# A change to a kernel

A Trainium2 kernel in Tile for eight cores. Each change is traced through the code before it is run; then its result is given, and at the end why.

## The inputs

From the reference program:

~~~python
kernel_name = 'mk_sandwich_d1_jaxref_r8_d74506'
~~~

The reference program's inputs, by name, type and shape, before any split over the cores:

~~~text
L0_attn_x: bfloat16 [16, 256, 128]
L0_attn_w_qkv: bfloat16 [384, 128]
L0_attn_b_qkv: bfloat16 [384]
L0_attn_w_o: bfloat16 [128, 128]
L0_attn_b_o: bfloat16 [128]
L0_ffn_Wqkv: bfloat16 [384, 128]
L0_ffn_bqkv: bfloat16 [384]
L0_ffn_Wo: bfloat16 [128, 128]
L0_ffn_bo: bfloat16 [128]
L0_ffn_g1: bfloat16 [128]
L0_ffn_be1: bfloat16 [128]
L0_ffn_g2: bfloat16 [128]
L0_ffn_be2: bfloat16 [128]
L0_ffn_Wg: bfloat16 [8, 128]
L0_ffn_W1: bfloat16 [8, 128, 512]
L0_ffn_b1: bfloat16 [8, 512]
L0_ffn_W2: bfloat16 [8, 512, 128]
L0_ffn_b2: bfloat16 [8, 128]
~~~

## The kernel

This version passes the check below. Lines that stand in the diff are not repeated here, as marked.

~~~python
from contextlib import ExitStack
import ml_dtypes
import numpy as np
import concourse.bass as bass
import concourse.tile as tile
from concourse import mybir
from concourse.kernels.custom_comms.mesh import tile_mesh_allgather_device, tile_mesh_alltoall_device
F32 = mybir.dt.float32
BF16 = mybir.dt.bfloat16
F16 = mybir.dt.float16
ALU = mybir.AluOpType
AF = mybir.ActivationFunctionType
AX = mybir.AxisListType
EPS = 1e-5
GROUPS = [list(range(8))]
LN_EXP_SET = 6
CAP = 64
def input_shard_spec():
    return {"L0_attn_x": (("core_a", "core_b", "hbm"), None, None)}
def _consts():
    p = np.arange(128)
    eye = np.eye(128)
    pos = p % 8
    bf = np.zeros((128, 7, 128), np.float32)
    bf[:, 0] = eye
    bf[:, 1] = eye - 1.0 / 128
    bf[:, 2] = p[:, None] < p[None, :]
    bf[:, 3] = 1.0
    for r in range(8):
        bf[r, 4] = pos == r
        bf[r, 5] = -30000.0 * (pos != r)
# ... lines 32 to 38 stand in the diff
        f32[:, 128 + k] = (p % 32) // 8 == k
        f32[:, 132 + k] = p + 128 * k
    f32[:, 136:152] = np.tile(float(CAP) * np.arange(8), 2)[None, :]
    f32[:, 152:168] = np.tile(8.0 - np.arange(8), 2)[None, :]
    h = np.zeros((128, 512 + 256), np.float16)
    h[:, :512] = np.arange(512)[None, :]
    h[:, 512:640] = eye
    h[:, 640:768] = 1.0
    return bf.astype(ml_dtypes.bfloat16), f32, h
def kernel(tc: tile.TileContext, ins: dict, outs: list) -> None:
    nc = tc.nc
    out = outs[0]
    x = ins["L0_attn_x"]
    cb_np, cf_np, ch_np = _consts()
    cb_d = nc.inline_tensor(cb_np, name="cb")
    cf_d = nc.inline_tensor(cf_np, name="cf")
    ch_d = nc.inline_tensor(ch_np, name="ch")
    V, A, G, T = nc.vector, nc.scalar, nc.gpsimd, nc.tensor
    with (
        tc.tile_pool(name="const", bufs=1) as cp,
        tc.tile_pool(name="work", bufs=1) as wk,
        tc.tile_pool(name="rot", bufs=3) as rot,
        tc.tile_pool(name="psa", bufs=2, space=bass.MemoryType.PSUM) as psa,
        tc.tile_pool(name="psp", bufs=1, space=bass.MemoryType.PSUM) as psp,
        ExitStack() as st1,
    ):
        A.add_instruction(
            mybir.InstLoadActFuncSet(
                name=nc.get_next_instruction_name(), engine=mybir.EngineType.Activation,
                act_func_set_id=LN_EXP_SET, ins=[], outs=[],
            )
        )
        psb = st1.enter_context(tc.tile_pool(name="psb", bufs=2, space=bass.MemoryType.PSUM))
        def acc(dt=F32, n=512):
            return psa.tile([128, n], dt, name="acc", tag="acc")
        def bank(which, dt=F32, n=512):
            return psp.tile([128, n], dt, name=which, tag=which)
        def wt(shape, dt, name):
            return wk.tile(shape, dt, name=name)
        x0 = wt([128, 4, 128], BF16, "x0")
        for s in range(2):
            (nc.sync, nc.scalar)[s].dma_start(
                out=x0[64 * s : 64 * s + 64, :, :].rearrange("p b d -> p (b d)"),
                in_=x[s].rearrange("(n b) d -> n (b d)", b=4),
            )
        cb = cp.tile([128, cb_np.shape[1]], BF16, name="cb")
# ... lines 85 to 90 stand in the diff
        nc.sync.dma_start(out=brow[0:3, :], in_=ins["L0_attn_b_qkv"][:].rearrange("(t p) -> t p", p=128))
        cf = cp.tile([128, cf_np.shape[1]], F32, name="cf")
        G.dma_start(out=cf[:], in_=cf_d[:, :])
        wo1 = cp.tile([128, 128], BF16, name="wo1")
        nc.sync.dma_start(out=wo1[:], in_=ins["L0_attn_w_o"][:, :])
        nc.sync.dma_start(out=cb[:, 256:], in_=cb_d[:, 256:])
        nc.sync.dma_start(out=brow[3:6, :], in_=ins["L0_ffn_bqkv"][:].rearrange("(t p) -> t p", p=128))
        for k, nm in enumerate(("L0_attn_b_o", "L0_ffn_bo", "L0_ffn_g1", "L0_ffn_be1")):
            nc.sync.dma_start(out=brow[6 + k : 7 + k, :], in_=ins[nm][:].unsqueeze(0))
        wq2 = cp.tile([128, 3, 128], BF16, name="wq2")
        nc.sync.dma_start(out=wq2[:], in_=ins["L0_ffn_Wqkv"][:, :].rearrange("(t p) d -> p t d", p=128))
        wo2 = cp.tile([128, 128], BF16, name="wo2")
        nc.sync.dma_start(out=wo2[:], in_=ins["L0_ffn_Wo"][:, :])
        wg = cp.tile([8, 128], BF16, name="wg")
        nc.sync.dma_start(out=wg[:], in_=ins["L0_ffn_Wg"][:, :])
        gb = cp.tile([128, 4, 128], BF16, name="gb")
        for k, nm in enumerate(("L0_ffn_g1", "L0_ffn_be1", "L0_ffn_g2", "L0_ffn_be2")):
            nc.sync.dma_start(out=gb[:, k, :], in_=ins[nm][:].partition_broadcast(128))
        ch = cp.tile([128, ch_np.shape[1]], F16, name="ch")
        nc.sync.dma_start(out=ch[:], in_=ch_d[:, :])
        iota, ident16, ones16 = ch[:, 0:512], ch[:, 512:640], ch[:, 640:768]
        b1p = cp.tile([128, 4, 128], BF16, name="b1p")
        G.memset(b1p[:], 0.0)
        nc.sync.dma_start(out=b1p[0:8, :, :], in_=ins["L0_ffn_b1"][:, :].rearrange("(k e) (c f) -> (e c) k f", e=2, c=4))
        b2b = cp.tile([128, 4, 128], BF16, name="b2b")
        b2v = ins["L0_ffn_b2"][:, :].rearrange("(k e) d -> e k d", e=2)
        for e in range(2):
            nc.sync.dma_start(out=b2b[64 * e : 64 * e + 64, :, :], in_=b2v[e].partition_broadcast(64))
        w1 = cp.tile([128, 8, 512], BF16, name="w1")
        nc.sync.dma_start(out=w1[:], in_=ins["L0_ffn_W1"][:, :, :].rearrange("e d f -> d e f"))
        w2 = cp.tile([128, 32, 128], BF16, name="w2")
# ... lines 122 to 139 stand in the diff
            )
        a32 = wt([128, 4, 128], F32, "a32")
        a16 = wt([128, 4, 128], BF16, "a16")
        alo = wt([128, 4, 128], BF16, "alo")
        mv, rs = stats(x0, 4, "ln0")
        for b in range(4):
            norm(V, a16[:, b, :], x0[:, b, :], mv, rs, b)
        pt = acc(BF16, 1024)
        for b in range(4):
            T.transpose(pt[:, 128 * b : 128 * b + 128], a16[:, b, :], ident)
        aT = wt([128, 2, 4, 64], BF16, "aT")
        for s in range(2):
            (V.tensor_copy if s == 0 else A.copy)(
                out=aT[:, s], in_=pt[:, 0:512].rearrange("p (b s n) -> p s b n", b=4, s=2)[:, s],
            )
        aT = aT[:].rearrange("p s b t -> p (s b t)")
        def transpose_w(w, name):
            pt = acc(BF16, 1024)
            for t in range(3):
                T.transpose(pt[:, 128 * t : 128 * t + 128], w[:, t, :], ident)
            o = cp.tile([128, 3, 128], BF16, name=name)
            V.tensor_copy(out=o[:].rearrange("p t e -> p (t e)"), in_=pt[:, 0:384])
            return o
        wq1T = transpose_w(wq1, "wq1T")
        pb = acc(BF16, 1024)
        T.transpose(pb[:, 0:3], brow[0:3, :], ident[0:3, 0:3])
        bc1 = cp.tile([128, 3], F32, name="bc1")
        V.tensor_copy(out=bc1[:], in_=pb[:, 0:3])
        kT = wt([128, 512], BF16, "kT")
        qb = wt([128, 512], BF16, "qb")
        q4 = wt([128, 4, 512], BF16, "q4")
        vA = wt([128, 4, 16, 9], BF16, "vA")
        G.memset(vA[:, :, :, 8:9], 1.0)
        for s in range(2):
            cs = slice(256 * s, 256 * s + 256)
            pq = acc()
            T.matmul(pq[:, 0:256], lhsT=wq1T[:, 0, :], rhs=aT[:, cs], start=True, stop=True)
            pk = acc()
            T.matmul(pk[:, 0:256], lhsT=wq1T[:, 1, :], rhs=aT[:, cs], start=True, stop=True)
            V.tensor_scalar(out=qb[:, cs], in0=pq[:, 0:256], scalar1=bc1[:, 0:1], scalar2=None, op0=ALU.add)
            A.activation(out=kT[:, cs], in_=pk[:, 0:256], func=AF.Identity, bias=bc1[:, 1:2])
            for k in range(4):
                V.tensor_scalar(out=q4[:, k, cs], in0=qb[:, cs], scalar1=cf[:, 128 + k : 129 + k], scalar2=None, op0=ALU.mult)
            pv = acc()
            for m in range(2):
# ... lines 185 to 279 stand in the diff
                tc, x1[:].rearrange("p b d -> p (b d)"), x1s[:].rearrange("p b d -> p (b d)"),
# ... lines 281 to 328 stand in the diff
            q2 = wt([128, 4, 256], BF16, "q2%d" % g)
            G.memset(q2[:], 0.0)
            v2 = wt([128, 2, 4, 33], BF16, "v2%d" % g)
# ... lines 332 to 339 stand in the diff
            c32 = wt([128, 2, 128], F32, N("c32"))
            clo = wt([128, 2, 128], BF16, N("clo"))
            for b in range(2):
                norm(V, c16[:, b, :], x1[:, b, :], mv, rs, b)
# ... lines 344 to 446 stand in the diff
            for b in range(2):
# ... lines 448 to 460 stand in the diff
            DT = wt([128, 4, 256], BF16, N("DT"))
# ... lines 462 to 471 stand in the diff
                    for c in range(4):
                        o = 256 * e2 + 64 * c
                        T.matmul(
# ... lines 475 to 505 stand in the diff
            for b in range(2):
                V.tensor_scalar(out=z4[:, b, :], in0=z4[:, b, :], scalar1=mv[:, b, 0:1], scalar2=None, op0=ALU.subtract)
            fin = wt([128, 2, 128], BF16, N("fin"))
            for b in range(2):
                V.scalar_tensor_tensor(out=fin[:, b, :], in0=z4[:, b, :], scalar=rs[:, b : b + 1], in1=x1[:, b, :], op0=ALU.mult, op1=ALU.add)
            return fin
        def gather(g, fin):
            al = wt([128, 8, 256], BF16, "al%d" % g)
            tile_mesh_allgather_device(tc, al[:], fin[:].rearrange("p b d -> p (b d)"), "R p f -> S p R f", replica_groups=GROUPS)
# ... lines 515 to 523 stand in the diff
~~~

## The check

Each version is built for the chip and then run in the instruction-level simulator with its race detector on. The run must end, and the outputs must be finite and agree with the reference within bounds. A version can fail by a data race, a semaphore race, a deadlock, NaN or inf, wrong values, a read of memory that it has not written, or a refusal by the build. The simulator fills memory that was never written with NaN and refuses most reads of bytes that still belong to an earlier tile. Tile gives a tile its slot at its first write; tiles of one tag take their slots in the order in which the code first writes them, while other ready work may be reordered; a deadlock over slots is found when the kernel is built.

## Change 1, to the kernel above

~~~diff
--- before.py
+++ after.py
@@ -32,7 +32,9 @@
     blk = np.zeros((128, 8, 64), np.float32)
     for r in range(8):
         blk[r, r] = 1.0
-    bf = np.concatenate([bf.reshape(128, -1), blk.reshape(128, -1)], 1)
+    base = np.zeros((128, 2, 8), np.float32)
+    base[0] = float(CAP) * np.arange(8)
+    bf = np.concatenate([bf.reshape(128, -1), blk.reshape(128, -1), base.reshape(128, -1)], 1)
     f32 = np.zeros((128, 128 + 4 + 4 + 16 + 16), np.float32)
     f32[:, 0:128] = eye - 1.0 / 128
     for k in range(4):
@@ -85,6 +87,7 @@
         nc.sync.dma_start(out=cb[:, 0:256], in_=cb_d[:, 0:256])
         ident, cen, tri, ones_b, mskl, mskr = (cb[:, 128 * k : 128 * k + 128] for k in range(6))
         blk = cb[:, 896 : 896 + 512]
+        base16 = cb[:, 1408:1424]
         wq1 = cp.tile([128, 3, 128], BF16, name="wq1")
         nc.scalar.dma_start(out=wq1[:], in_=ins["L0_attn_w_qkv"][:, :].rearrange("(t p) d -> p t d", p=128))
         brow = cp.tile([12, 128], BF16, name="brow")
@@ -122,18 +125,23 @@
         nc.sync.dma_start(out=w2[:], in_=ins["L0_ffn_W2"][:, :, :].rearrange("e (c p) d -> p (e c) d", p=128))
         epsc = cp.tile([128, 1], F32, name="epsc")
         V.memset(epsc[:], EPS)
-        def stats(src, n, name):
+        def moments(src, n, name):
             st = wt([128, n, 6], F32, name + "_st")
             mv = wt([128, n, 2], F32, name + "_mv")
-            ln = wt([128, n], F32, name + "_ln")
-            rs = wt([128, n], F32, name + "_rs")
             for b in range(n):
                 V.bn_stats(out=st[:, b, :], in_=src[:, b, :])
             for b in range(n):
                 V.bn_aggr(out=mv[:, b, :], in_=st[:, b, :])
+            return mv
+        def rstd(mv, n, name):
+            ln = wt([128, n], F32, name + "_ln")
+            rs = wt([128, n], F32, name + "_rs")
             A.activation(out=ln[:], in_=mv[:, :, 1], func=AF.Ln, bias=epsc[:])
             A.activation(out=rs[:], in_=ln[:], func=AF.Exp, scale=-0.5)
-            return mv, rs
+            return rs
+        def stats(src, n, name):
+            mv = moments(src, n, name)
+            return mv, rstd(mv, n, name)
         def norm(eng, dst, src, mv, rs, b):
             eng.tensor_scalar(
                 out=dst, in0=src, scalar1=mv[:, b, 0:1], scalar2=rs[:, b : b + 1], op0=ALU.subtract, op1=ALU.mult
@@ -185,95 +193,78 @@
                 t = 2 * s + m
                 T.matmul(pv[:, 128 * m : 128 * m + 128], lhsT=aT[:, 128 * t : 128 * t + 128], rhs=wq1T[:, 2, :], start=True, stop=True)
             V.tensor_copy(out=vA[:, 2 * s : 2 * s + 2, :, 0:8], in_=pv[:, 0:256].rearrange("p (t h c) -> p t h c", t=2, h=16))
-        pb = acc(BF16, 1024)
-        T.transpose(pb[:, 0:12], brow[:], ident[0:12, 0:12])
-        bc = cp.tile([128, 12], F32, name="bc")
-        V.tensor_copy(out=bc[:, 0:10], in_=pb[:, 0:10])
-        bcb = cp.tile([128, 12], BF16, name="bcb")
-        V.tensor_copy(out=bcb[:, 0:10], in_=pb[:, 0:10])
-        pw = acc()
-        T.matmul(pw[:, 0:128], lhsT=wo1[:], rhs=cen, start=True, stop=True)
-        wo1T = cp.tile([128, 128], BF16, name="wo1T")
-        V.tensor_copy(out=wo1T[:], in_=pw[:, 0:128])
-        bo1p = cp.tile([128, 128], BF16, name="bo1p")
-        G.memset(bo1p[:], 0.0)
-        pw = acc()
-        T.matmul(pw[0:1, 0:128], lhsT=bcb[:, 2:3], rhs=wo1T[:], start=True, stop=False)
-        T.matmul(pw[0:1, 0:128], lhsT=bcb[:, 6:7], rhs=cen, start=False, stop=True)
-        V.tensor_copy(out=bo1p[0:1, :], in_=pw[0:1, 0:128])
         for b in range(4):
             norm(G, a32[:, b, :], x0[:, b, :], mv, rs, b)
             G.tensor_tensor(out=alo[:, b, :], in0=a32[:, b, :], in1=a16[:, b, :], op=ALU.subtract)
         SC1 = float(1.0 / np.sqrt(np.float32(128)))
         SC2 = float(1.0 / np.sqrt(32.0))
-        ahead = {}
-        def attention1(g):
-            hT = wt([128, 256], BF16, "hT%d" % g)
-            po = bank("po")
-            pov = po[:, 0:288].rearrange("p (h c) -> p h c", h=32)
-            pr = acc() if g == 0 else bank("pr")
+        sct = {}
+        steps = [(s, ip, m) for s in range(2) for ip in range(2) for m in range(2)]
+        def scores(n):
+            g, (s, ip, m) = n // 8, steps[n % 8]
+            sc = sct[n] = psb.tile([128, 1024], F32, name="sc", tag="big")
+            for i2 in range(2):
+                i = 2 * ip + i2
+                T.matmul(
+                    sc[:, 512 * i2 : 512 * i2 + 512].rearrange("p (j l) -> p j l", j=4),
+                    lhsT=kT[32 * i : 32 * i + 32, 256 * s + 128 * m : 256 * s + 128 * m + 128],
+                    rhs=q4[32 * i : 32 * i + 32, :, 256 * s + 128 * g : 256 * s + 128 * g + 128],
+                    start=True, stop=True, tile_position=(32 * i, 0),
+                )
+        hTs, pos = {}, {}
+        def heads(g, s):
+            po = pos.pop((g, s))
+            pov = po[:, 0:144].rearrange("p (h c) -> p h c", h=16)
+            rc = wt([128, 16], F32, "rc%d%d" % (g, s))
+            V.reciprocal(out=rc[:], in_=pov[:, :, 8])
+            hd = wt([128, 16, 8], BF16, "hd%d%d" % (g, s))
+            V.tensor_tensor(out=hd[:], in0=pov[:, :, 0:8], in1=rc[:].unsqueeze(2).to_broadcast([128, 16, 8]), op=ALU.mult)
+            pt = acc(BF16, 1024)
+            T.transpose(pt[:, 0:128], hd[:].rearrange("p h c -> p (h c)"), ident)
+            V.tensor_copy(
+                out=hTs[g][:].rearrange("p (b s n) -> p s b n", b=2, s=2)[:, s],
+                in_=pt[:, 0:128].rearrange("p (b n) -> p b n", b=2),
+            )
+        def step(n):
+            g, (s, ip, m) = n // 8, steps[n % 8]
+            if n % 8 == 0:
+                hTs[g] = wt([128, 256], BF16, "hT%d" % g)
+            if (ip, m) == (0, 0):
+                pos[g, s] = bank("po%d" % s)
+            e = rot.tile([128, 8, 128], BF16, name="ex", tag="ex")
+            A.activation(out=e[:].rearrange("p j l -> p (j l)"), in_=sct.pop(n)[:], func=AF.Exp, scale=SC1)
+            if n + 2 < 16:
+                scores(n + 2)
+            pov = pos[g, s][:, 0:144].rearrange("p (h c) -> p h c", h=16)
+            for ij in range(8):
+                h = 8 * ip + ij
+                T.matmul(
+                    pov[:, h, :], lhsT=e[:, ij, :], rhs=vA[:, 2 * s + m, h, :],
+                    start=(ip == 0 and m == 0 and ij == 0), stop=(m == 1), skip_group_check=True,
+                )
+        prs, x1ss, lns = {}, {}, {}
+        def residual(g):
+            pr = prs[g] = bank("po0")
             prv = pr[:, 0:256].rearrange("p (b d) -> p b d", b=2)
-            steps = [(s, ip, m) for s in range(2) for ip in range(2) for m in range(2)]
-            sct = {}
-            def scores(t):
-                s, ip, m = steps[t]
-                sc = sct[t] = psb.tile([128, 1024], F32, name="sc", tag="big")
-                for i2 in range(2):
-                    i = 2 * ip + i2
-                    T.matmul(
-                        sc[:, 512 * i2 : 512 * i2 + 512].rearrange("p (j l) -> p j l", j=4),
-                        lhsT=kT[32 * i : 32 * i + 32, 256 * s + 128 * m : 256 * s + 128 * m + 128],
-                        rhs=q4[32 * i : 32 * i + 32, :, 256 * s + 128 * g : 256 * s + 128 * g + 128],
-                        start=True, stop=True, tile_position=(32 * i, 0),
-                    )
-            if g == 0:
-                scores(0)
-                scores(1)
-            else:
-                sct.update(ahead)
-            for t, (s, ip, m) in enumerate(steps):
-                e = rot.tile([128, 8, 128], BF16, name="ex", tag="ex")
-                A.activation(out=e[:].rearrange("p j l -> p (j l)"), in_=sct[t][:], func=AF.Exp, scale=SC1)
-                if t + 2 < 8:
-                    scores(t + 2)
-                elif g == 0:
-                    g = 1
-                    sct, keep = {}, sct
-                    scores(t - 6)
-                    ahead.update(sct)
-                    g, sct = 0, keep
-                for ij in range(8):
-                    h = 8 * ip + ij
-                    T.matmul(
-                        pov[:, 16 * s + h, :], lhsT=e[:, ij, :], rhs=vA[:, 2 * s + m, h, :],
-                        start=(t == 0 and ij == 0), stop=(m == 1), skip_group_check=True,
-                    )
             for b in range(2):
                 T.matmul(prv[:, b, :], lhsT=ident, rhs=a16[:, 2 * g + b, :], start=(b == 0), stop=False, skip_group_check=True)
                 T.matmul(prv[:, b, :], lhsT=ident, rhs=alo[:, 2 * g + b, :], start=False, stop=False, skip_group_check=True)
                 T.matmul(prv[:, b, :], lhsT=ones_b, rhs=bo1p[:], start=False, stop=False, skip_group_check=True)
-            rc = wt([128, 32], F32, "rc%d" % g)
-            V.reciprocal(out=rc[:], in_=pov[:, :, 8])
-            hd = wt([128, 32, 8], BF16, "hd%d" % g)
-            V.tensor_tensor(out=hd[:], in0=pov[:, :, 0:8], in1=rc[:].unsqueeze(2).to_broadcast([128, 32, 8]), op=ALU.mult)
-            pt = acc(BF16, 1024)
-            for s in range(2):
-                T.transpose(pt[:, 128 * s : 128 * s + 128], hd[:, 16 * s : 16 * s + 16, :].rearrange("p h c -> p (h c)"), ident)
-            V.tensor_copy(
-                out=hT[:].rearrange("p (b s n) -> p s b n", b=2, s=2),
-                in_=pt[:, 0:256].rearrange("p (s b n) -> p s b n", s=2, b=2),
-            )
+        def project(g):
+            prv = prs[g][:, 0:256].rearrange("p (b d) -> p b d", b=2)
             for b in range(2):
                 T.matmul(
-                    prv[:, b, :], lhsT=hT[:, 128 * b : 128 * b + 128], rhs=wo1T[:], start=False, stop=True, skip_group_check=True
+                    prv[:, b, :], lhsT=hTs[g][:, 128 * b : 128 * b + 128], rhs=wo1T[:], start=False, stop=True, skip_group_check=True
                 )
-            mv, rs = stats(prv, 2, "ln1%d" % g)
-            x1s = wt([128, 2, 128], F32, "x1s%d" % g)
+            lns[g] = moments(prv, 2, "ln1%d" % g)
+        def finish1(g):
+            prv = prs[g][:, 0:256].rearrange("p (b d) -> p b d", b=2)
+            rs = rstd(lns[g], 2, "ln1%d" % g)
+            x1s = x1ss[g] = wt([128, 2, 128], F32, "x1s%d" % g)
             for b in range(2):
                 V.scalar_tensor_tensor(
                     out=x1s[:, b, :], in0=prv[:, b, :], scalar=rs[:, b : b + 1], in1=x0[:, 2 * g + b, :], op0=ALU.mult, op1=ALU.add
                 )
-            return x1s
         def exchange(g, x1s):
             x1 = wt([128, 2, 128], F32, "x1%d" % g)
             tile_mesh_alltoall_device(
@@ -281,48 +272,66 @@
                 pattern="R (s S a) f -> S (R s a) f", sizes={"S": 8, "R": 8, "s": 2, "a": 8}, replica_groups=GROUPS,
             )
             return x1
-        x1s0 = attention1(0)
-        x1_0 = exchange(0, x1s0)
-        wq2T = transpose_w(wq2, "wq2T")
-        pb = acc(BF16, 1024)
-        T.transpose(pb[:, 0:128], wo2[:], ident)
-        T.transpose(pb[:, 128:136], wg[:], ident[0:8, 0:8])
-        wo2T = cp.tile([128, 128], BF16, name="wo2T")
-        V.tensor_copy(out=wo2T[:], in_=pb[:, 0:128])
-        wgT = cp.tile([128, 8], BF16, name="wgT")
-        V.tensor_copy(out=wgT[:], in_=pb[:, 128:136])
-        bo2p = cp.tile([128, 128], BF16, name="bo2p")
+        def cpt(shape, dt, name):
+            return cp.tile(shape, dt, name=name)
+        bc, bcb = cpt([128, 12], F32, "bc"), cpt([128, 12], BF16, "bcb")
+        wo1T, wq2T, wo2T = cpt([128, 128], BF16, "wo1T"), cpt([128, 3, 128], BF16, "wq2T"), cpt([128, 128], BF16, "wo2T")
+        wgT, wgp, bo2c = cpt([128, 8], BF16, "wgT"), cpt([128, 8], F32, "wgp"), cpt([128, 1], F32, "bo2c")
+        bo1p, bo2p = cpt([128, 128], BF16, "bo1p"), cpt([128, 128], BF16, "bo2p")
+        gch, gcl, goh, gol = (cpt([128, 8], BF16, n) for n in ("gch", "gcl", "goh", "gol"))
+        colb, lc = cpt([128, 2, 128], BF16, "colb"), cpt([128, 8], F32, "lc")
+        G.memset(bo1p[:], 0.0)
         G.memset(bo2p[:], 0.0)
-        pw = acc()
-        T.matmul(pw[0:1, 0:128], lhsT=bcb[:, 5:6], rhs=wo2T[:], start=True, stop=False)
-        T.matmul(pw[0:1, 0:128], lhsT=bcb[:, 7:8], rhs=ident, start=False, stop=True)
-        V.tensor_copy(out=bo2p[0:1, :], in_=pw[0:1, 0:128])
-        wgp = cp.tile([128, 8], F32, name="wgp")
-        V.tensor_scalar(out=wgp[:], in0=wgT[:], scalar1=bc[:, 8:9], scalar2=None, op0=ALU.mult)
-        pw = acc()
-        T.matmul(pw[:, 0:8], lhsT=cf[:, 0:128], rhs=wgp[:], start=True, stop=True)
-        def split(src, name):
-            hi = cp.tile([128, 8], BF16, name=name + "h")
-            lo = cp.tile([128, 8], BF16, name=name + "l")
-            V.tensor_copy(out=hi[:], in_=src)
-            V.tensor_tensor(out=lo[:], in0=src, in1=hi[:], op=ALU.subtract)
-            return hi, lo
-        gch, gcl = split(pw[:, 0:8], "gc")
-        pw = acc()
-        T.matmul(pw[:, 0:8], lhsT=wo2[:], rhs=gch[:], start=True, stop=False)
-        T.matmul(pw[:, 0:8], lhsT=wo2[:], rhs=gcl[:], start=False, stop=True)
-        goh, gol = split(pw[:, 0:8], "go")
-        colb = cp.tile([128, 2, 128], BF16, name="colb")
-        pw = acc()
-        T.matmul(pw[:, 0:1], lhsT=wo2T[:], rhs=bcb[:, 5:6], start=True, stop=True)
-        bo2c = cp.tile([128, 1], F32, name="bo2c")
-        V.tensor_tensor(out=bo2c[:], in0=pw[:, 0:1], in1=bc[:, 7:8], op=ALU.add)
-        V.tensor_copy(out=colb[:, 0, :], in_=bo2c[:].to_broadcast([128, 128]))
-        V.tensor_copy(out=colb[:, 1, :], in_=bc[:, 9:10].to_broadcast([128, 128]))
-        pw = acc()
-        T.matmul(pw[:, 0:8], lhsT=colb[:, 1, :], rhs=wgT[:], start=True, stop=True)
-        lc = cp.tile([128, 2, 8], F32, name="lc")
-        V.tensor_copy(out=lc[:], in_=pw[:, 0:8].unsqueeze(1).to_broadcast([128, 2, 8]))
+        def prep():
+            pb = acc(BF16, 1024)
+            T.transpose(pb[:, 0:12], brow[:], ident[0:12, 0:12])
+            pw = acc()
+            T.matmul(pw[:, 0:128], lhsT=wo1[:], rhs=cen, start=True, stop=True)
+            V.tensor_copy(out=bc[:, 0:10], in_=pb[:, 0:10])
+            V.tensor_copy(out=bcb[:, 0:10], in_=pb[:, 0:10])
+            V.tensor_copy(out=wo1T[:], in_=pw[:, 0:128])
+            yield
+            pw = acc()
+            T.matmul(pw[0:1, 0:128], lhsT=bcb[:, 2:3], rhs=wo1T[:], start=True, stop=False)
+            T.matmul(pw[0:1, 0:128], lhsT=bcb[:, 6:7], rhs=cen, start=False, stop=True)
+            V.tensor_copy(out=bo1p[0:1, :], in_=pw[0:1, 0:128])
+            yield
+            pt = acc(BF16, 1024)
+            for t in range(3):
+                T.transpose(pt[:, 128 * t : 128 * t + 128], wq2[:, t, :], ident)
+            V.tensor_copy(out=wq2T[:].rearrange("p t e -> p (t e)"), in_=pt[:, 0:384])
+            yield
+            pb = acc(BF16, 1024)
+            T.transpose(pb[:, 0:128], wo2[:], ident)
+            T.transpose(pb[:, 128:136], wg[:], ident[0:8, 0:8])
+            V.tensor_copy(out=wo2T[:], in_=pb[:, 0:128])
+            V.tensor_copy(out=wgT[:], in_=pb[:, 128:136])
+            V.tensor_scalar(out=wgp[:], in0=wgT[:], scalar1=bc[:, 8:9], scalar2=None, op0=ALU.mult)
+            V.tensor_copy(out=colb[:, 1, :], in_=bc[:, 9:10].to_broadcast([128, 128]))
+            yield
+            pw = acc()
+            T.matmul(pw[:, 0:8], lhsT=cf[:, 0:128], rhs=wgp[:], start=True, stop=True)
+            V.tensor_copy(out=gch[:], in_=pw[:, 0:8])
+            V.tensor_tensor(out=gcl[:], in0=pw[:, 0:8], in1=gch[:], op=ALU.subtract)
+            yield
+            pw = acc()
+            T.matmul(pw[0:1, 0:128], lhsT=bcb[:, 5:6], rhs=wo2T[:], start=True, stop=False)
+            T.matmul(pw[0:1, 0:128], lhsT=bcb[:, 7:8], rhs=ident, start=False, stop=True)
+            V.tensor_copy(out=bo2p[0:1, :], in_=pw[0:1, 0:128])
+            pw = acc()
+            T.matmul(pw[:, 0:1], lhsT=wo2T[:], rhs=bcb[:, 5:6], start=True, stop=True)
+            V.tensor_tensor(out=bo2c[:], in0=pw[:, 0:1], in1=bc[:, 7:8], op=ALU.add)
+            V.tensor_copy(out=colb[:, 0, :], in_=bo2c[:].to_broadcast([128, 128]))
+            yield
+            pw = acc()
+            T.matmul(pw[:, 0:8], lhsT=wo2[:], rhs=gch[:], start=True, stop=False)
+            T.matmul(pw[:, 0:8], lhsT=wo2[:], rhs=gcl[:], start=False, stop=True)
+            V.tensor_copy(out=goh[:], in_=pw[:, 0:8])
+            V.tensor_tensor(out=gol[:], in0=pw[:, 0:8], in1=goh[:], op=ALU.subtract)
+            pw = acc()
+            T.matmul(pw[:, 0:8], lhsT=colb[:, 1, :], rhs=wgT[:], start=True, stop=True)
+            V.tensor_copy(out=lc[:], in_=pw[:, 0:8])
+            yield
         g1b, be1b, g2b, be2b = (gb[:, k, :] for k in range(4))
         q2s, v2s = [], []
         for g in range(2):
@@ -332,8 +341,42 @@
             G.memset(v2[:, :, :, 32:33], 1.0)
             q2s.append(q2)
             v2s.append(v2)
+        x1 = [None, None]
+        pieces = prep()
+        ET = mybir.EngineType
+        with tc.manual_schedule(engines={ET.PE, ET.Activation, ET.DVE}):
+            scores(0)
+            scores(1)
+            for n in range(16):
+                step(n)
+                if n == 4:
+                    heads(0, 0)
+                elif n == 6:
+                    residual(0)
+                elif n == 8:
+                    heads(0, 1)
+                    project(0)
+                elif n == 11:
+                    finish1(0)
+                    x1[0] = exchange(0, x1ss[0])
+                elif n == 13:
+                    heads(1, 0)
+                elif n == 14:
+                    residual(1)
+                if n not in (4, 6, 8, 9):
+                    next(pieces, None)
+            heads(1, 1)
+            project(1)
+            finish1(1)
+            x1[1] = exchange(1, x1ss[1])
+        st1.close()
+        psc = st1.enter_context(tc.tile_pool(name="psc", bufs=4, space=bass.MemoryType.PSUM))
         def layer2(g, x1):
             N = lambda nm: "%s%d" % (nm, g)
+            def bk(tag, dt=F32, n=512):
+                if g == 1:
+                    return psc.tile([128, n], dt, name="cc", tag="cc")
+                return acc(dt, n) if tag == "acc" else bank(tag, dt, n)
             ev = V.tensor_copy if g == 0 else A.copy
             mv, rs = stats(x1, 2, N("ln2"))
             c16 = wt([128, 2, 128], BF16, N("c16"))
@@ -344,103 +387,112 @@
             for b in range(2):
                 norm(G, c32[:, b, :], x1[:, b, :], mv, rs, b)
                 G.tensor_tensor(out=clo[:, b, :], in0=c32[:, b, :], in1=c16[:, b, :], op=ALU.subtract)
-            pt = acc(BF16, 1024)
+            pt = bk("acc", BF16, 1024)
             for b in range(2):
                 T.transpose(pt[:, 128 * b : 128 * b + 128], c16[:, b, :], ident)
             cT = wt([128, 256], BF16, N("cT"))
             ev(out=cT[:], in_=pt[:, 0:256])
-            pq = acc()
+            pq = bk("acc")
             T.matmul(pq[:, 0:256], lhsT=wq2T[:, 0, :], rhs=cT[:], start=True, stop=True)
-            pk = acc()
+            pk = bk("acc")
             T.matmul(pk[:, 0:256], lhsT=wq2T[:, 1, :], rhs=cT[:], start=True, stop=True)
             q2, v2 = q2s[g], v2s[g]
+            k2 = wt([128, 256], BF16, N("k2"))
+            if g == 1:
+                A.activation(out=k2[:], in_=pk[:, 0:256], func=AF.Identity, bias=bc[:, 4:5])
+            else:
+                V.tensor_scalar(out=k2[:], in0=pk[:, 0:256], scalar1=bc[:, 4:5], scalar2=None, op0=ALU.add)
             for h in range(4):
                 ps = slice(32 * h, 32 * h + 32)
-                if g == 1 and h % 2:
+                if h == 3:
                     A.activation(out=q2[ps, h, :], in_=pq[ps, 0:256], func=AF.Identity, bias=bc[ps, 3:4])
                 else:
                     V.tensor_scalar(out=q2[ps, h, :], in0=pq[ps, 0:256], scalar1=bc[ps, 3:4], scalar2=None, op0=ALU.add)
-            k2 = wt([128, 256], BF16, N("k2"))
-            A.activation(out=k2[:], in_=pk[:, 0:256], func=AF.Identity, bias=bc[:, 4:5])
-            pv = acc()
+            pv = bk("acc")
             for b in range(2):
                 T.matmul(pv[:, 128 * b : 128 * b + 128], lhsT=cT[:, 128 * b : 128 * b + 128], rhs=wq2T[:, 2, :], start=True, stop=True)
-            V.tensor_copy(out=v2[:, :, :, 0:32], in_=pv[:, 0:256].rearrange("p (t h c) -> p t h c", t=2, h=4))
-            po = acc()
+            ev(out=v2[:, :, :, 0:32], in_=pv[:, 0:256].rearrange("p (t h c) -> p t h c", t=2, h=4))
+            po = bk("po1")
             pov = po[:, 0:264].rearrange("p (b h c) -> p b h c", b=2, h=4)
             h2 = wt([128, 2, 128], BF16, N("h2"))
-            for b in range(2):
-                sc = acc()
+            scs = []
+            for b in range(2):
+                sc = bk("acc")
+                scs.append(sc)
                 scv = sc[:].rearrange("p (h q) -> p h q", h=4)
                 T.matmul(scv, lhsT=mskl, rhs=mskr.unsqueeze(1).to_broadcast([128, 4, 128]), start=True, stop=False)
                 T.matmul(scv, lhsT=k2[:, 128 * b : 128 * b + 128], rhs=q2[:, :, 128 * b : 128 * b + 128], start=False, stop=True)
+            for b in range(2):
                 e = rot.tile([128, 4, 128], BF16, name="e2", tag="e2")
-                A.activation(out=e[:].rearrange("p h q -> p (h q)"), in_=sc[:], func=AF.Exp, scale=SC2)
+                A.activation(out=e[:].rearrange("p h q -> p (h q)"), in_=scs[b][:], func=AF.Exp, scale=SC2)
                 for h in range(4):
-                    T.matmul(pov[:, b, h, :], lhsT=e[:, h, :], rhs=v2[:, b, h, :], start=True, stop=True)
-                rc = rot.tile([128, 4], F32, name="rc2", tag="rc2")
-                V.reciprocal(out=rc[:], in_=pov[:, b, :, 32])
-                V.tensor_tensor(
-                    out=h2[:, b, :].rearrange("p (h c) -> p h c", h=4), in0=pov[:, b, :, 0:32],
-                    in1=rc[:].unsqueeze(2).to_broadcast([128, 4, 32]), op=ALU.mult,
-                )
-            pt = acc(BF16, 1024)
+                    T.matmul(
+                        pov[:, b, h, :], lhsT=e[:, h, :], rhs=v2[:, b, h, :],
+                        start=(b == 0 and h == 0), stop=True, skip_group_check=True,
+                    )
+            rc = wt([128, 2, 4], F32, N("rc2"))
+            V.reciprocal(out=rc[:], in_=pov[:, :, :, 32])
+            V.tensor_tensor(
+                out=h2[:].rearrange("p b (h c) -> p b h c", h=4), in0=pov[:, :, :, 0:32],
+                in1=rc[:].unsqueeze(3).to_broadcast([128, 2, 4, 32]), op=ALU.mult,
+            )
+            pt = bk("acc", BF16, 1024)
             for b in range(2):
                 T.transpose(pt[:, 128 * b : 128 * b + 128], clo[:, b, :], ident)
             cTl = wt([128, 256], BF16, N("cTl"))
             ev(out=cTl[:], in_=pt[:, 0:256])
-            pr = acc()
+            pr = bk("po0")
             prv = pr[:, 0:256].rearrange("p (b d) -> p b d", b=2)
-            pg = acc()
-            pgv = pg[:, 0:16].rearrange("p (b e) -> p b e", b=2)
+            for b in range(2):
+                T.matmul(prv[:, b, :], lhsT=ident, rhs=c16[:, b, :], start=(b == 0), stop=False, skip_group_check=True)
+                T.matmul(prv[:, b, :], lhsT=ident, rhs=clo[:, b, :], start=False, stop=False, skip_group_check=True)
+                T.matmul(prv[:, b, :], lhsT=ones_b, rhs=bo2p[:], start=False, stop=False, skip_group_check=True)
             h2T = wt([128, 2, 128], BF16, N("h2T"))
-            pt = acc(BF16, 1024)
+            pt = bk("acc", BF16, 1024)
             for b in range(2):
                 T.transpose(pt[:, 128 * b : 128 * b + 128], h2[:, b, :], ident)
             ev(out=h2T[:].rearrange("p b d -> p (b d)"), in_=pt[:, 0:256])
             for b in range(2):
+                T.matmul(prv[:, b, :], lhsT=h2T[:, b, :], rhs=wo2T[:], start=False, stop=True, skip_group_check=True)
+            pg = bk("po1")
+            pgv = pg[:, 0:16].rearrange("p (b e) -> p b e", b=2)
+            for b in range(2):
                 bs = slice(128 * b, 128 * b + 128)
-                T.matmul(pgv[:, b, :], lhsT=cT[:, bs], rhs=gch[:], start=True, stop=False)
-                T.matmul(pgv[:, b, :], lhsT=cT[:, bs], rhs=gcl[:], start=False, stop=False)
-                T.matmul(pgv[:, b, :], lhsT=cTl[:, bs], rhs=gch[:], start=False, stop=False)
-                T.matmul(pgv[:, b, :], lhsT=colb[:, 0, :], rhs=gch[:], start=False, stop=False)
-                T.matmul(pgv[:, b, :], lhsT=h2T[:, b, :], rhs=goh[:], start=False, stop=False)
-                T.matmul(pgv[:, b, :], lhsT=h2T[:, b, :], rhs=gol[:], start=False, stop=True)
-            for b in range(2):
-                T.matmul(prv[:, b, :], lhsT=ident, rhs=c16[:, b, :], start=True, stop=False)
-                T.matmul(prv[:, b, :], lhsT=ident, rhs=clo[:, b, :], start=False, stop=False)
-                T.matmul(prv[:, b, :], lhsT=ones_b, rhs=bo2p[:], start=False, stop=False)
-                T.matmul(prv[:, b, :], lhsT=h2T[:, b, :], rhs=wo2T[:], start=False, stop=True)
+                kw = dict(skip_group_check=True)
+                T.matmul(pgv[:, b, :], lhsT=cT[:, bs], rhs=gch[:], start=(b == 0), stop=False, **kw)
+                T.matmul(pgv[:, b, :], lhsT=cT[:, bs], rhs=gcl[:], start=False, stop=False, **kw)
+                T.matmul(pgv[:, b, :], lhsT=cTl[:, bs], rhs=gch[:], start=False, stop=False, **kw)
+                T.matmul(pgv[:, b, :], lhsT=colb[:, 0, :], rhs=gch[:], start=False, stop=False, **kw)
+                T.matmul(pgv[:, b, :], lhsT=h2T[:, b, :], rhs=goh[:], start=False, stop=False, **kw)
+                T.matmul(pgv[:, b, :], lhsT=h2T[:, b, :], rhs=gol[:], start=False, stop=True, **kw)
             mv, rs = stats(prv, 2, N("ln3"))
             u = wt([128, 2, 128], F32, N("u"))
             y16 = wt([128, 2, 128], BF16, N("y16"))
-            y32 = wt([128, 2, 128], F32, N("y32"))
             for b in range(2):
                 V.scalar_tensor_tensor(out=u[:, b, :], in0=prv[:, b, :], scalar=mv[:, b, 0:1], in1=g1b, op0=ALU.subtract, op1=ALU.mult)
             lg = wt([128, 2, 8], F32, N("lg"))
             mx = wt([128, 2], F32, N("mx"))
+            mi = wt([128, 2], F32, N("mi"))
             oh = wt([128, 2, 8], BF16, N("oh"))
             sl = wt([128, 2, 8], F32, N("sl"))
             slot = wt([128, 2], F32, N("slot"))
             rank8 = cf[:, 152:168].rearrange("p (b e) -> p b e", b=2)
             bc8 = lambda t: t[:].unsqueeze(2).to_broadcast([128, 2, 8])
-            V.tensor_tensor(out=lg[:], in0=pgv, in1=bc8(rs), op=ALU.mult)
-            V.tensor_tensor(out=lg[:], in0=lg[:], in1=lc[:], op=ALU.add)
+            for b in range(2):
+                V.scalar_tensor_tensor(out=lg[:, b, :], in0=pgv[:, b, :], scalar=rs[:, b : b + 1], in1=lc[:], op0=ALU.mult, op1=ALU.add)
             V.tensor_reduce(out=mx[:], in_=lg[:], axis=AX.X, op=ALU.max)
-            V.tensor_tensor(out=lg[:], in0=lg[:], in1=bc8(mx), op=ALU.is_ge)
-            V.tensor_tensor(out=lg[:], in0=lg[:], in1=rank8, op=ALU.mult)
-            V.tensor_reduce(out=mx[:], in_=lg[:], axis=AX.X, op=ALU.max)
-            V.tensor_tensor(out=oh[:], in0=rank8, in1=bc8(mx), op=ALU.is_equal)
+            for b in range(2):
+                V.scalar_tensor_tensor(out=lg[:, b, :], in0=lg[:, b, :], scalar=mx[:, b : b + 1], in1=rank8[:, b, :], op0=ALU.is_ge, op1=ALU.mult)
+            V.tensor_reduce(out=mi[:], in_=lg[:], axis=AX.X, op=ALU.max)
+            V.tensor_tensor(out=oh[:], in0=rank8, in1=bc8(mi), op=ALU.is_equal)
             for b in range(2):
                 V.scalar_tensor_tensor(out=y16[:, b, :], in0=u[:, b, :], scalar=rs[:, b : b + 1], in1=be1b, op0=ALU.mult, op1=ALU.add)
-                G.tensor_scalar(out=y32[:, b, :], in0=u[:, b, :], scalar1=rs[:, b : b + 1], scalar2=None, op0=ALU.mult)
-                G.tensor_tensor(out=y32[:, b, :], in0=y32[:, b, :], in1=be1b, op=ALU.add)
-            pp = acc()
+            pp = bk("po1")
             ppv = pp[:, 0:16].rearrange("p (b e) -> p b e", b=2)
-            T.matmul(pp[:, 0:16], lhsT=tri, rhs=oh[:].rearrange("p b e -> p (b e)"), start=True, stop=False, skip_group_check=True)
+            T.matmul(pp[:, 0:16], lhsT=ones_b, rhs=base16, start=True, stop=False, skip_group_check=True)
+            T.matmul(pp[:, 0:16], lhsT=tri, rhs=oh[:].rearrange("p b e -> p (b e)"), start=False, stop=False, skip_group_check=True)
             T.matmul(ppv[:, 1, :], lhsT=ones_b, rhs=oh[:, 0, :], start=False, stop=True, skip_group_check=True)
-            V.tensor_tensor(out=sl[:], in0=ppv, in1=cf[:, 136:152].rearrange("p (b e) -> p b e", b=2), op=ALU.add)
-            V.tensor_tensor(out=sl[:], in0=sl[:], in1=oh[:], op=ALU.mult)
+            V.tensor_tensor(out=sl[:], in0=ppv, in1=oh[:], op=ALU.mult)
             V.tensor_reduce(out=slot[:], in_=sl[:], axis=AX.X, op=ALU.add)
             D = wt([128, 2, 512], BF16, N("D"))
             dg = wt([128, 2, 128], F16, N("dg"))
@@ -448,13 +500,13 @@
                 V.tensor_scalar(out=D[:, b, :], in0=iota, scalar1=slot[:, b : b + 1], scalar2=None, op0=ALU.is_equal)
             for b in range(2):
                 V.tensor_scalar(out=dg[:, b, :], in0=ident16, scalar1=slot[:, b : b + 1], scalar2=None, op0=ALU.mult)
-            pd = acc()
+            pd = bk("acc")
             for b in range(2):
                 T.matmul(pd[:], lhsT=y16[:, b, :], rhs=D[:, b, :], start=(b == 0), stop=(b == 1))
             xd = wt([128, 512], BF16, N("xd"))
             A.copy(out=xd[:, 0:256], in_=pd[:, 0:256])
             V.tensor_copy(out=xd[:, 256:512], in_=pd[:, 256:512])
-            ps = acc()
+            ps = bk("po1")
             T.matmul(ps[:, 0:256], lhsT=ones16, rhs=dg[:].rearrange("p b t -> p (b t)"), start=True, stop=True)
             slb = wt([128, 256], F16, N("slb"))
             A.copy(out=slb[:], in_=ps[:, 0:256])
@@ -462,10 +514,13 @@
             for k in range(4):
                 V.tensor_scalar(out=DT[:, k, :], in0=slb[:], scalar1=cf[:, 132 + k : 133 + k], scalar2=None, op0=ALU.is_equal)
             osb = wt([128, 4, 128], BF16, N("osb"))
-            pm = psa.tile([128, 512], F32, name="pm", tag="acc")
+            pm = bk("po0")
             pmv = pm[:, 0:256].rearrange("p (b d) -> p b d", b=2)
-            for k in range(4):
-                ph = acc()
+            for b in range(2):
+                T.matmul(pmv[:, b, :], lhsT=ident, rhs=y16[:, b, :], start=(b == 0), stop=False, skip_group_check=True)
+            hes = {}
+            def up(k):
+                ph = bk("acc")
                 T.matmul(ph[:], lhsT=b1p[:, k, :], rhs=blk, start=True, stop=False, skip_group_check=True)
                 for e2 in range(2):
                     e = 2 * k + e2
@@ -475,31 +530,41 @@
                             ph[:, o : o + 64], lhsT=w1[:, e, 128 * c : 128 * c + 128], rhs=xd[:, 64 * e : 64 * e + 64],
                             start=False, stop=(e2 == 1 and c == 3), skip_group_check=True,
                         )
-                he = rot.tile([128, 2, 4, 64], BF16, name="he", tag="he")
+                he = hes[k] = rot.tile([128, 2, 4, 64], BF16, name="he", tag="he")
                 hev = he[:].rearrange("p e c t -> p (e c t)")
-                if k % 2:
+                if k % 2 == 0:
                     A.activation(out=hev, in_=ph[:], func=AF.Relu)
                 else:
                     V.tensor_scalar(out=hev, in0=ph[:], scalar1=0.0, scalar2=None, op0=ALU.max)
-                po = acc()
+            def down(k):
+                po = bk("po1")
                 for c in range(4):
                     for e2 in range(2):
                         T.matmul(
-                            po[64 * e2 : 64 * e2 + 64, 0:128], lhsT=he[:, e2, c, :], rhs=w2[:, 4 * (2 * k + e2) + c, :],
+                            po[64 * e2 : 64 * e2 + 64, 0:128], lhsT=hes[k][:, e2, c, :], rhs=w2[:, 4 * (2 * k + e2) + c, :],
                             start=(c == 0), stop=(c == 3), tile_position=(0, 64 * e2),
                         )
                 V.tensor_tensor(out=osb[:, k, :], in0=po[:, 0:128], in1=b2b[:, k, :], op=ALU.add)
+            def combine(k):
                 for b in range(2):
                     T.matmul(
                         pmv[:, b, :], lhsT=DT[:, k, 128 * b : 128 * b + 128], rhs=osb[:, k, :],
-                        start=(k == 0 and b == 0), stop=(k == 3), skip_group_check=True,
+                        start=False, stop=(k == 3), skip_group_check=True,
                     )
+            up(0)
+            up(1)
+            for k in range(4):
+                down(k)
+                if k + 2 < 4:
+                    up(k + 2)
+                if k:
+                    combine(k - 1)
+            combine(3)
             z = wt([128, 2, 128], F32, N("z"))
-            V.tensor_tensor(out=z[:], in0=pmv, in1=y32[:], op=ALU.add)
-            mv, rs = stats(z, 2, N("ln4"))
+            mv, rs = stats(pmv, 2, N("ln4"))
             z4 = wt([128, 2, 128], F32, N("z4"))
             for b in range(2):
-                V.scalar_tensor_tensor(out=z[:, b, :], in0=z[:, b, :], scalar=mv[:, b, 0:1], in1=g2b, op0=ALU.subtract, op1=ALU.mult)
+                V.scalar_tensor_tensor(out=z[:, b, :], in0=pmv[:, b, :], scalar=mv[:, b, 0:1], in1=g2b, op0=ALU.subtract, op1=ALU.mult)
             for b in range(2):
                 V.scalar_tensor_tensor(out=z4[:, b, :], in0=z[:, b, :], scalar=rs[:, b : b + 1], in1=be2b, op0=ALU.mult, op1=ALU.add)
             mv, rs = stats(z4, 2, N("ln5"))
@@ -515,9 +580,5 @@
             ov = out[:, :, :].rearrange("s (R a g b) d -> g R s a (b d)", R=8, a=8, g=2)[g]
             for R in range(8):
                 (nc.sync if R % 2 else nc.scalar).dma_start(out=ov[R], in_=al[:, R, :])
-        x1s1 = attention1(1)
-        x1_1 = exchange(1, x1s1)
-        f0 = layer2(0, x1_0)
-        gather(0, f0)
-        f1 = layer2(1, x1_1)
-        gather(1, f1)
+        for g in range(2):
+            gather(g, layer2(g, x1[g]))
~~~

### Trace

1. Hunks in order.
   - `_consts`: `bf` gains 16 columns (`base`), so `cb` goes from 1408 to 1424 columns; `base16` is its view.
   - `stats` is split into `moments` and `rstd`.
   - `attention1` becomes `scores`, `step`, `heads`, `residual`, `project` and `finish1`. The `psp` tags `po` and `pr` become `po0` and `po1`; `ex`, `big` and `acc` stay.
   - Weight preparation becomes the generator `prep()`, using `acc`.
   - A loop of 16 trips runs under `tc.manual_schedule(engines={ET.PE, ET.Activation, ET.DVE})`; then `st1.close()` and a pool `psc` with 4 buffers.
   - `layer2`: banks through `bk`, `y32` removed, base slots through a matmul, `lc` of shape [128, 8], experts split into `up`, `down`, `combine`.
   - The tail becomes one loop over g.

2. Constants. Columns: 7*128 = 896, plus 8*64 = 512, gives 1408, plus 16 gives 1424, matching `cb[:, 1408:1424]`. Both loads (`0:256` and `256:`) cover them. Only row 0 of `base` is nonzero, so `ones_b` against `base16` gives 64*e on every output row. The largest, 448 = 7*64, is exact in bf16. This replaces the add of `cf[:, 136:152]` correctly.

3. PSUM space. During the loop: `acc` 2 banks, `big` 2 tiles of 4 KiB = 4 banks, `po0` and `po1` 1 each, total 8. After `st1.close()` the 4 banks of `psb` go and `psc` takes 4 of 2 KiB: again 8. An `ExitStack` can be entered again after `close()`. Space fits.

4. Are the prepared weights written before they are read? `if n not in (4, 6, 8, 9): next(pieces, None)` runs pieces at n = 0, 1, 2, 3, 5, 7, 10. The seven pieces are: `bc`/`wo1T`, `bo1p`, `wq2T`, `wo2T`/`wgT`, `gch`, `bo2p`/`bo2c`, `goh`/`lc`. `bo1p` is written at n = 1 and first read by `residual(0)` at n = 6. `wo1T` (n = 0) precedes `project(0)` at n = 8. Everything for `layer2` is done by n = 10. Later calls return `None`. Ordering here holds.

5. Scores. `scores(0)` and `scores(1)` fill both `big` slots. `step(0)` emits the Exp that reads `sct.pop(0)`, then `scores(2)`, which waits only on that Exp, earlier in the code. At n = 13 the last `scores(15)` is issued. The Exp of trip n always precedes the write that reuses its slot, so this tag makes progress.

6. The `po0` and `po1` tags, one buffer each, traced by trip. `pos[g, s] = bank("po%d" % s)` runs when `(ip, m) == (0, 0)`, that is at n = 0, 4, 8, 12.
   - n = 0: tile P00 on `po0`, written in trips 0 to 3.
   - n = 4: tile P01 on `po1`; then `heads(0, 0)` reads P00, its last reader.
   - n = 6: `residual(0)` does `prs[g] = bank("po0")`. Tile R0 takes the `po0` slot after the P00 reads. Its six matmuls open the sum with `stop=False`.
   - n = 8: `step(8)` has g = 1, s = 0, so tile P10 is also `bank("po0")`, and its 8 matmuls into `pov` are emitted within `step(8)`.
   - n = 8, after `step(8)`: `heads(0, 1)`, then `project(0)`, whose two matmuls write `prv` of R0 and whose `moments(prv, 2, ...)` reads it.
   - n = 11: `finish1(0)` reads R0 again through `in0=prv[:, b, :]`.

7. Can P10 get its slot in trip 8? The single slot of `po0` belongs to R0 until every accessor of R0 is done: `project(0)` and `finish1(0)`. P10 gets the slot at its first write, the first matmul of `step(8)`. So that matmul must wait for the R0 matmuls of `project(0)`, and for the DVE reads at n = 11.

8. Could the scheduler lift `project(0)` ahead of `step(8)`? In free scheduling it could: `heads(0, 1)` depends only on trips 4 to 7, and `project(0)` needs only `hTs[0]`, `wo1T` and R0. The loop, however, stands inside `tc.manual_schedule` naming PE, Activation and DVE, which by its name and engine list fixes the written order on those queues. The body of that call is not printed. On PE the order is then: `step(8)` matmuls, transpose of `heads(0, 1)`, `project(0)` matmuls. The first waits on a release that follows the last, in one queue. That is a cycle. The Trainium skill's PSUM page has MATMULs starting and completing in program order, so the chip offers no overtaking either.

9. Does moving to the other bank hide in some line? The same step quotes `"po0"` literally for both g. For g = 1, `residual(1)` at n = 14 follows `heads(1, 0)` at n = 13, which reads P10 last; nothing takes `po0` until `layer2`, so that use is sound. P11 on `po1` at n = 12 follows `heads(0, 1)` at n = 8, also sound. Only R0 spans another tile's opening: it is live over 6..11 while P10 opens at 8.

10. Would overwriting be a possible result instead? Slots are handed out per live tile, so P10 cannot alias R0; the wait has no way to be met. A cycle over slots is found when the kernel is built.

11. Remaining places. Accumulation in `pov` of `step` clears bits once with `start=(ip == 0 and m == 0 and ij == 0)`; other heads' columns then overwrite first and add at m = 1, which the skill's account of zero regions supports. The `pg`, `pp` and `pr` banks of `layer2` likewise start once. `down` writes column tiles on different quadrants, so their `start` flags do not clear each other.

12. `layer2` slots. For g = 0, `scs` holds both `acc` slots while `po` is in `po1`; the Exps release them before the `clo` transposes need one. `pm` on `po0` follows the last read of `prv` (`u`). `up(0)` and `up(1)` use two `acc` slots, each emptied by its relu. For g = 1 four slots hold `prv` or `pm` plus short-lived tiles. No cycle appears. `gcl` reads one PSUM operand and one SBUF operand, legal on VectorE. Names such as `rc00` and `rc20` do not collide.

13. Weighing. The `po0` conflict of trip 8 is certain on any schedule that keeps the written PE order, and it is met at build time, before any value is computed. The bf16 `y16` residual in place of `y32` is only a small precision loss. The forecast is a deadlock over the `po0` slot, with the unseen body of `manual_schedule` as the remaining doubt.

Verdict before the run: it deadlocks (chance of passing: 6 in 100).

### Result

The version deadlocked.

~~~text
concourse.bass_interp.DeadlockException: Deadlock detected!
Tile po0_428 (needed by I-434, InstMatmult from kernel.py::241) is waiting for a slot of tag 'po0' (without tag= or offset=, a tile's tag is its name) of pool 'psp' (bufs=1); all of that tag's slots are held by po0_399.
If the tiles on a line above must be live at the same time, raise bufs= for their tag or give some of them another tag.
Core 0, ins I-435, InstMatmult from kernel.py::241 deadlocked waiting for instruction I-434, InstMatmult from kernel.py::241 to start in instruction I-435
Core 0, ins I-436, InstMatmult from kernel.py::241 deadlocked waiting for instruction I-434, InstMatmult from kernel.py::241 to start in instruction I-436
Core 0, ins I-438, InstMatmult from kernel.py::241 deadlocked waiting for instruction I-434, InstMatmult from kernels/tile_own_0
~~~

## Trying a fix

Steps 6 to 8 found this fault. I-434, at line 241, is the first matmul of `step(8)`, the first write of po0_428; po0_399 is R0 from `residual(0)`. The message is cut at I-438. R0 needs `po1` between `heads(0, 1)` and trip 12; trip 6 is too early.

~~~diff
--- before.py
+++ after.py
@@ -245,5 +245,5 @@
         prs, x1ss, lns = {}, {}, {}
         def residual(g):
-            pr = prs[g] = bank("po0")
+            pr = prs[g] = bank("po%d" % (1 - g))
             prv = pr[:, 0:256].rearrange("p (b d) -> p b d", b=2)
             for b in range(2):
@@ -352,8 +352,7 @@
                 if n == 4:
                     heads(0, 0)
-                elif n == 6:
-                    residual(0)
                 elif n == 8:
                     heads(0, 1)
+                    residual(0)
                     project(0)
                 elif n == 11:
~~~

On `po1`, P01 ends with `heads(0, 1)`, R0 spans trips 8 to 11, and P11 opens at 12. On `po0`, P10 spans 8 to 13 and R1 opens at 14. Every release precedes the next first write in code order, and the bank total stays 8. Remaining risks are faults the deadlock hid: the exchange inside the manual schedule, and the bf16 `y16` residual against the bounds. Chance of passing: 84 in 100.

The patched version passed the check.

The run confirms that the slots, the exchange in the loop and the `y16` residual pass; the patched version was not run on a chip. The patch cures the deadlock. It gives up the early `residual(0)` of trip 6, whose six matmuls now follow `heads(0, 1)`. "R0 needs `po1`" is too strong: an `acc` bank, two buffers with short-lived tiles, would do by the code.

## Why change 1 failed

The rule that decides the case is Tile's: with `bufs=1`, a second tile of a tag gets the slot only after every accessor of the first is done. Here the matmuls of `project(0)`, accessors of R0, are written after the first write of `step(8)` on the same queue. The message's lines on the slot and the printed code show it.

Before the change, `attention1` kept its sums apart: `po` had its own tag, and `pr` came from `acc()` for g = 0 and from `bank("pr")` for g = 1. No `po` tile competed with an open residual sum; for g = 0 the short-lived `pt` shared the `acc` tag with it, which has two buffers.

On a chip. The build stops while the instructions are being ordered, so no program exists and nothing reaches a chip.

The trace in hindsight. Steps 6 and 7 hold and decided the case. Step 8 rested on the unprinted body of `tc.manual_schedule`, read by its name and engine list; the deadlock fits that reading. The patched version also bears out what steps 12 and 13 say of the `layer2` slots and of `y16` in place of `y32`: both stand there unchanged and meet the check.

To carry over. Where instructions keep their written order and tiles with different roles share a tag, list each tile's first write and last accessor. If all slots of the tag are held when a tile is first written, and each holder still has an accessor that cannot run until that write has run, the build ends in a deadlock.
